# A change to a kernel

A Trainium2 kernel in Tile. Each change is traced through the code before it is run; then its result is given, and at the end why.

## The inputs

From the reference program:

~~~python
kernel_name = 'mk_decoder_postln_d1_seqx_r4_27f9b8'
~~~

The reference program's inputs, by name, type and shape:

~~~text
x: float32 [2, 1024, 256]
ctx_1024: float32 [2, 77, 256]
L0_attn_Wq: float32 [256, 1024]
L0_attn_Wk: float32 [256, 1024]
L0_attn_Wv: float32 [256, 1024]
L0_attn_Wo: float32 [1024, 256]
L0_attn_bo: float32 [256]
L0_xattn_w_q: float32 [256, 1024]
L0_xattn_w_k: float32 [256, 1024]
L0_xattn_w_v: float32 [256, 1024]
L0_xattn_w_o: float32 [1024, 256]
L0_ffn_w_r: float32 [256, 1]
L0_ffn_b_r: float32 [1]
L0_ffn_W1: float32 [256, 1024]
L0_ffn_b1: float32 [1024]
L0_ffn_W2: float32 [1024, 256]
L0_ffn_b2: float32 [256]
~~~

## The kernel

This version passes the check below. Parts that the changes do not touch are left out, as marked.

~~~python
from contextlib import ExitStack
import concourse.bass as bass
import concourse.tile as tile
from concourse import mybir
from concourse._compat import with_exitstack
from concourse.masks import make_causal_mask, make_identity, make_upper_triangular
F32 = mybir.dt.float32
U32 = mybir.dt.uint32
AF = mybir.ActivationFunctionType
ALU = mybir.AluOpType
AX = mybir.AxisListType
PSUM = bass.MemoryType.PSUM
DRAM = bass.MemoryType.DRAM
P, R32 = 128, 32
B, T, C = 2, 1024, 256
H, D = 16, 64
INNER = H * D
S = 77
FF = 1024
NT = T // P
NC = C // P
NP = INNER // P
NF = FF // P
NB = 512
KEEP = T // 2
SCALE = D**-0.5
EPS = 1e-5
MASKED = -1e30
# ... lines 29 to 52 left out
):
    nc = tc.nc
    V, A, G, TE = nc.vector, nc.scalar, nc.gpsimd, nc.tensor
    const = ctx.enter_context(tc.tile_pool(name="const", bufs=1))
    xpool = ctx.enter_context(tc.tile_pool(name="x", bufs=2))
    work = ctx.enter_context(tc.tile_pool(name="work", bufs=2))
    small = ctx.enter_context(tc.tile_pool(name="small", bufs=4))
    dram = ctx.enter_context(tc.tile_pool(name="dram", bufs=2, space=DRAM))
    turn = [0]
    def evacuate(dst, src):
        turn[0] ^= 1
        if turn[0]:
            V.tensor_copy(dst, src)
        else:
            A.copy(dst, src)
    ident = const.tile([P, P], F32)
    make_identity(nc, ident)
    causal = const.tile([P, P], F32)
    make_causal_mask(nc, causal, MASKED)
    neg_half = const.tile([P, 1], F32)
    G.memset(neg_half, -0.5)
    ones = const.tile([P, P], F32)
    G.memset(ones, 1.0)
    earlier = const.tile([P, P], F32)
    make_upper_triangular(nc, earlier, diag=False)
    place = const.tile([P, NT], F32)
    G.iota(place, [[P, NT]], 0, 1, allow_small_or_imprecise_dtypes=True)
    def load_wide(w, tag):
        t = wpool.tile([P, NC, INNER], F32, tag=tag, name=f"w_{tag}")
        nc.sync.dma_start(t, w.rearrange("(c p) n -> p c n", p=P))
        return t
    def load_tall(w):
        t = wpool.tile([P, NP, C], F32, tag="tall", name="w_tall", bufs=2)
        nc.sync.dma_start(t, w.rearrange("(c p) n -> p c n", p=P))
        return t
    def load_x(b):
        t = xpool.tile([P, NT, C + 1], F32, tag="x", name=f"x_{b}")
        nc.sync.dma_start(t[:, :, :C], x[b].rearrange("(t p) c -> p t c", p=P))
        G.iota(t[:, :, C], [[P, NT]], b * T, 1, allow_small_or_imprecise_dtypes=True)
        return t
    def transposed_tile(dst, src, i, pool):
        pt = pool.tile([P, NC, P], F32, tag="t", name="pt_x")
        for c in range(NC):
            TE.transpose(pt[:, c, :], src[:, i, c * P : (c + 1) * P], ident)
        evacuate(dst[:, :, i * P : (i + 1) * P], pt)
    def layernorm(dst, y):
        st = small.tile([P, 6], F32, tag="st", name="st")
        V.bn_stats(st, y)
        mv = small.tile([P, 2], F32, tag="mv", name="mv", bufs=8)
        V.bn_aggr(mv, st)
        ve = small.tile([P, 1], F32, tag="ve", name="ve", bufs=8)
        V.tensor_scalar(ve, mv[:, 1:2], EPS, None, ALU.add)
        rs = small.tile([P, 1], F32, tag="rs", name="rs", bufs=8)
        G.tensor_tensor(rs, ve, neg_half, ALU.pow)
        return lambda: V.tensor_scalar(dst, y, mv[:, 0:1], rs, ALU.subtract, ALU.mult)
    def project_tile(attn_t, cols, w, pool, tag):
        po = pool.tile([P, C], F32, tag=tag, name="po_proj")
        for c in range(NP):
            TE.matmul(po, attn_t[:, c, cols], w[:, c, :], start=(c == 0), stop=(c == NP - 1))
        return po
    bo = const.tile([P, C], F32)
    b2 = const.tile([P, C], F32)
    b_r = const.tile([P, 1], F32)
    b1 = const.tile([P, NF], F32)
    w_r = const.tile([P, C], F32)
    cx = const.tile([S, B, C], F32)
# ... lines 119 to 121 left out
    with (
        tc.tile_pool(name="early1", bufs=1) as e1,
        tc.tile_pool(name="early2", bufs=2) as e2,
        tc.tile_pool(name="self2", bufs=2) as s2,
        tc.tile_pool(name="self1", bufs=1) as s1,
        tc.tile_pool(name="ps_s", bufs=2, space=PSUM) as ps_s,
        tc.tile_pool(name="ring", bufs=4, space=PSUM) as ring,
    ):
        cos = e1.tile([P, T], F32, name="cos")
        sin = e1.tile([P, T], F32, name="sin")
        fence = s1.tile([P, T], F32, name="fence")
        G.memset(fence[:, : T - P], 0.0)
        G.tensor_copy(fence[:, T - P :], causal)
        wo = s1.tile([P, NP, C], F32, name="wo")
        p_t = s1.tile([P, (NT + 1) * NT, P], F32, name="pT")
        attn_d = [dram.tile([NP, P, T], F32, tag="attn", name="attn_d") for _ in range(B)]
        x_ts = {}
        xs = [xpool.tile([P, NT, C + 1], F32, tag="x", name="x_0")]
        def load(t, src):
            return lambda: nc.sync.dma_start(t, src)
        later = {
# ... lines 143 to 151 left out
        def turn_x(b, first, last):
            if b not in x_ts:
                x_ts[b] = e1.tile([P, NC, T], F32, tag="xT", name=f"xT_{b}")
            for i in range(first, last):
                transposed_tile(x_ts[b], xs[b], i, ring)
        swapped = lambda t: t.rearrange("(h two) i n -> h two (i n)", two=2)
        class Pair:
            def __init__(self, n):
                self.n, (self.b, self.hp) = n, keys[n]
                self.pp, self.raw, self.turned, self.p, self.spans = {}, {}, {}, {}, {}
                self.w = self.kq = self.v = self.out = None
            def weights(self):
                if self.w is not None:
                    return
                self.w = e2.tile([P, NC, 3, P], F32, tag="w", name="w_pair")
                cols = slice(self.hp * P, (self.hp + 1) * P)
                for i, w in enumerate((L0_attn_Wk, L0_attn_Wq, L0_attn_Wv)):
                    nc.sync.dma_start(self.w[:, :, i, :], w.rearrange("(c p) n -> p c n", p=P)[:, :, cols])
            def project(self, of, n):
                if self.kq is None:
                    self.kq = s2.tile([P, 2, T], F32, tag="kq", name="kq")
                toks = slice(n * NB, (n + 1) * NB)
                pp = self.pp[of, n] = ring.tile([P, NB], F32, tag="t", name="pp_kq")
                for c in range(NC):
                    TE.matmul(
                        pp, self.w[:, c, "kq".index(of), :], x_ts[self.b][:, c, toks],
                        start=(c == 0), stop=(c == NC - 1),
                    )
            def evacuated(self, of, n):
                if n not in self.raw:
                    self.raw[n] = e2.tile([P, 2, NB], F32, tag="raw", name="raw")
                A.copy(self.raw[n][:, "kq".index(of), :], self.pp[of, n])
            def swap(self, n):
                self.turned[n] = e2.tile([P, 2, NB], F32, tag="turned", name="turned")
                src, dst = swapped(self.raw[n]), swapped(self.turned[n])
                for i in range(2):
                    nc.sync.dma_start(dst[:, i, :], src[:, 1 - i, :])
            def twice(self, table, n):
                return table[:, n * NB : (n + 1) * NB].unsqueeze(1).to_broadcast([P, 2, NB])
            def cosine(self, n, E=G):
                E.tensor_tensor(self.kq[:, :, n * NB : (n + 1) * NB], self.raw[n], self.twice(cos, n), ALU.mult)
            def sine(self, n, E=G):
                E.tensor_tensor(self.turned[n], self.turned[n], self.twice(sin, n), ALU.mult)
            def rotated(self, n, E=G):
                dst = self.kq[:, :, n * NB : (n + 1) * NB]
                E.tensor_tensor(dst, dst, self.turned[n], ALU.add)
            def values(self, n):
                pv = self.pp["v", n] = ring.tile([P, NT // 2, P], F32, tag="t", name="pp_v")
                for i in range(NT // 2):
                    toks = slice((n + i) * P, (n + i + 1) * P)
                    for c in range(NC):
                        TE.matmul(
                            pv[:, i, :], x_ts[self.b][:, c, toks], self.w[:, c, 2, :],
                            start=(c == 0), stop=(c == NC - 1),
                        )
            def kept(self, n):
                if self.v is None:
                    self.v = e1.tile([P, NT, P], F32, tag="v", name="v")
                    self.v_d = dram.tile([R32, K4, P], F32, tag="v", name="v_d")
                A.copy(self.v[:, n : n + NT // 2, :], self.pp["v", n])
            def spread(self):
                for r in range(4):
                    nc.sync.dma_start(
                        self.v_d.rearrange("k (n r) d -> r k n d", r=4)[r], self.v[r * R32 : (r + 1) * R32, :, :]
                    )
            def copies(self):
                self.v4 = s1.tile([P, K4, P], F32, tag="v4", name="v4")
                for r in range(4):
                    nc.scalar.dma_start(self.v4[r * R32 : (r + 1) * R32, :, :], self.v_d)
            def scores(self, g):
                if g == 0:
                    self.sums = small.tile([P, 2, NT], F32, tag="sums", name="sums")
                spans, at = [], 0
                self.ps = [ps_s.tile([P, T], F32, tag="s", name="ps_scores") for _ in range(2)]
                for t in groups[g]:
                    end = at + (t + 1) * P
                    spans.append((t, slice(at, end)))
                    m = at
                    while m < end:
                        e = min(m - m % NB + NB, end)
                        for j in range(2):
                            rows = slice(j * D, (j + 1) * D)
                            TE.matmul(
                                self.ps[j][:, m:e], self.kq[rows, 1, t * P : (t + 1) * P],
                                self.kq[rows, 0, m - at : e - at], start=True, stop=True,
                            )
                        m = e
                    at = end
                self.spans[g] = spans
            def least(self, g, j):
                p = self.p[g, j] = s2.tile([P, T], F32, tag="p", name="p", bufs=5)
                neg = self.p[g, j, 0] = small.tile([P, len(groups[g])], F32, tag="neg", name="neg", bufs=6)
                for i, (t, span) in enumerate(self.spans[g]):
                    V.tensor_tensor_reduce(
                        p[:, span], self.ps[j][:, span], fence[:, T - (t + 1) * P :],
                        -SCALE, -MASKED, ALU.add, ALU.min, neg[:, i : i + 1],
                    )
            def exponentials(self, g, j):
                p, neg = self.p[g, j], self.p[g, j, 0]
                for i, (t, span) in enumerate(self.spans[g]):
                    A.activation(
                        p[:, span], p[:, span], AF.Exp, bias=neg[:, i : i + 1], scale=-1.0,
                        accum_out=self.sums[:, j, t : t + 1],
                    )
            def turn(self, g, j):
                for t, span in self.spans[g]:
                    first = (t, NT * (t + 1))[j]
                    step = (NT, 1)[j]
                    V.transpose(
                        p_t[:, first : first + t * step + 1 : step, :],
                        self.p[g, j][:, span].rearrange("p (n k) -> p n k", k=P),
                    )
            def sums_row(self):
                self.pr = ring.tile([2 * NT, P], F32, tag="t", name="pr_sums")
                TE.transpose(self.pr, self.sums.rearrange("p j t -> p (j t)"), ident)
            def inverse(self):
                self.inv = small.tile([2 * NT, P], F32, tag="inv", name="inv", bufs=2)
                V.reciprocal(self.inv, self.pr)
            def flat(self):
                self.inv_d = dram.tile([2, NT * P], F32, tag="inv", name="inv_d")
                nc.sync.dma_start(self.inv_d.rearrange("j (t q) -> (j t) q", q=P), self.inv)
            def along(self):
                self.over = s1.tile([P, NT, P], F32, tag="over", name="over")
                for j in range(2):
                    nc.sync.dma_start(
                        self.over[j * D : (j + 1) * D, :, :].rearrange("p t q -> p (t q)"),
                        self.inv_d[j, :].partition_broadcast(D),
                    )
            def output(self, n):
                if n == 0:
                    self.po = [ring.tile([P, NT, R32], F32, tag="t", name="po_self") for _ in range(4)]
# ... lines 283 to 295 left out
            def gathered(self, r):
                if self.out is None:
                    self.out = s2.tile([P, NT, P], F32, tag="out", name="out_pair")
                A.copy(self.out[:, :, r * R32 : (r + 1) * R32], self.po[r])
            def gathered_scaled(self, r):
                if self.out is None:
                    self.out = s2.tile([P, NT, P], F32, tag="out", name="out_pair")
                span = slice(r * R32, (r + 1) * R32)
                V.tensor_tensor(self.out[:, :, span], self.po[r], self.over[:, :, span], ALU.mult)
            def scaled(self):
                G.tensor_tensor(self.out, self.out, self.over, ALU.mult)
            def store(self):
                nc.sync.dma_start(
                    attn_d[self.b][self.hp], self.out.rearrange("p t q -> p (t q)")
                )
        class Closing:
            def __init__(self, b, i):
                self.b, self.i, self.y = b, i, None
            def load(self):
                i = self.i
                if self.b == 0:
                    self.n, at = NP, s2.tile([P, NP, P], F32, tag="at", name="attnT")
                else:
                    self.n, tag = NP - 1, ("raw", "turned", "raw", "turned", "at", "at")[i % 6]
                    at = (s2 if tag == "at" else e2).tile(
                        [P, NP, P] if tag == "at" else [P, 2, NB], F32, tag=tag, name="attnT"
                    )
                    if tag != "at":
                        at = at.rearrange("p i (c t) -> p (i c) t", t=P)
                self.at = at
                nc.sync.dma_start(
                    at[:, : self.n, :],
                    attn_d[self.b].rearrange("c p t -> p c t")[:, : self.n, i * P : (i + 1) * P],
                )
            def project(self):
                self.xb = work.tile([P, C], F32, tag="xb", name="xb", bufs=6)
                G.tensor_tensor(self.xb, xs[self.b][:, self.i, :C], bo, ALU.add)
                if (self.b, self.i) == (0, NT - 1):
                    self.po = ps_s.tile([P, T], F32, tag="s", name="po_proj")[:, :C]
                else:
                    self.po = ring.tile([P, C], F32, tag="t", name="po_proj")
                for c in range(NP):
                    of = self.at[:, c, :] if c < self.n else pairs[-1].out[:, self.i, :]
                    TE.matmul(self.po, of, wo[:, c, :], start=(c == 0), stop=(c == NP - 1))
            def keep(self):
                self.y = work.tile([P, C], F32, tag="y", name="y", bufs=6)
                A.copy(self.y, self.po)
                self.po = self.y
            def norm(self):
                if self.y is None:
                    self.y = work.tile([P, C], F32, tag="y", name="y", bufs=6)
                V.tensor_tensor(self.y, self.po, self.xb, ALU.add)
                self.finish = layernorm(xs[self.b][:, self.i, :C], self.y)
# ... lines 349 to 395 left out
        ending = """
# ... lines 397 to 399 left out
            15R00 15X11 15S2 14V6 14V7 15X10 15T20 15T21 14O0 15R01 15S3 14O3 5C 15R10 15l 15X21 13M 15T30 15X20
            15T31 15R11 15R21 15X30 15R20 15X31 15R30 14O1 13W 15S4 14Q 15T41 15T40 5U 15R31 14I 14O2 15X41
            15X40 6A 6C 15R40 15R41 15Q 15I 5Y 6U 15V0 14D 4Z 14B 6Y 15V1 15V2 15V3 7A 15V4 5Z 14M 15V5 7C 15V6
            6Z 14W 15D 15B 0f 1f 15V7 15O3 15O0 15O1 2f 15O2 0F 1F 0g 2F 0z 1g 1z 7U 2g 3f 2z 3F 3g 7Y 3z 4f 4F
            4g 7Z 5f 6f 7f 5F 6F 5g 6g 7F 4z 7g 5z 6z 7z
        """
        closings = [[Closing(b, i) for i in range(NT)] for b in range(B)]
# ... lines 407 to 412 left out
        def do(n, step):
            if (n, step) in done or not 0 <= n < (NT if step in closing else len(keys)):
                return
            if step in closing:
                b, act = closing[step]
                act(closings[b][n])
            elif step == "H":
                self_x.turn()
            elif step == "h":
                self_x.keep()
            else:
                if step[0] == "P" and n == NP and not any((n, s) in done for s, _ in steps if s[0] == "P"):
                    turn_x(1, 0, NT)
                if n == last and step[0] == "O":
                    pairs[n].gathered_scaled(int(step[1]))
                elif n == 0 and step in ("c0", "s0", "a0"):
                    {"c": pairs[0].cosine, "s": pairs[0].sine, "a": pairs[0].rotated}[step[0]](0, V)
                else:
                    acts[step[0]](pairs[n], step[1:])
                if step == "W":
                    for f in later.get(n, ()):
                        f()
            done.add((n, step))
        def follow(text):
            for item in text.split():
                step = item.lstrip("0123456789")
                do(int(item[: -len(step)]), step)
        class Second:
            def turn(self):
                self.pt = []
                for i in range(NH, NT, 2):
                    pt = ring.tile([P, NC, 2, P], F32, tag="t", name="pt_x")
                    for k in range(2):
                        for c in range(NC):
                            TE.transpose(pt[:, c, k, :], xs[0][:, i + k, c * P : (c + 1) * P], ident)
                    self.pt.append(pt)
            def keep(self):
                for i, pt in zip(range(NH, NT, 2), self.pt):
                    A.copy(
                        x_ts[0][:, :, i * P : (i + 2) * P], pt.rearrange("p c k q -> p c (k q)")
                    )
        NH = NT // 2
# ... lines 455 to 486 left out
    HS = H * S
    NK = -(-HS // P)
    wpool = ctx.enter_context(tc.tile_pool(name="weights", bufs=1))
    c1 = ctx.enter_context(tc.tile_pool(name="cross1", bufs=1))
    c2 = ctx.enter_context(tc.tile_pool(name="cross2", bufs=2))
    ps_x = ctx.enter_context(tc.tile_pool(name="ps_x", bufs=2, space=PSUM))
    ring = ctx.enter_context(tc.tile_pool(name="ring2", bufs=4, space=PSUM))
    wqk = c1.tile([P, NC, B, H, S], F32, name="wqk")
    packed = [c1.tile([P, NK, C], F32, name=f"packed_{b}") for b in range(B)]
    with tc.tile_pool(name="prepare", bufs=1) as c0:
        wk = load_wide(L0_xattn_w_k, "wk")
        wv = load_wide(L0_xattn_w_v, "wv")
        wq = load_wide(L0_xattn_w_q, "wq")
        wo = load_tall(L0_xattn_w_o)
        cx_t = c0.tile([P, NC, B, S], F32, name="cxT")
        for b in range(B):
            pt = ring.tile([P, NC, S], F32, tag="t", name="pt_cx")
            for c in range(NC):
                TE.transpose(pt[:, c, :], cx[:, b, c * P : (c + 1) * P], ident[:S, :S])
            evacuate(cx_t[:, :, b, :], pt)
        def context(w, name):
            t = c0.tile([P, NP, B, S], F32, name=name)
            for hp in range(NP):
                pk = ring.tile([P, B, S], F32, tag="t", name="pp_k2")
                for c in range(NC):
                    TE.matmul(
                        pk.rearrange("p b s -> p (b s)"),
                        w[:, c, hp * P : (hp + 1) * P],
                        cx_t[:, c, :, :].rearrange("p b s -> p (b s)"),
                        start=(c == 0), stop=(c == NC - 1),
                    )
                evacuate(t[:, hp, :, :], pk)
            return t
        k_t = context(wk, "kT")
        v_t = context(wv, "vT")
        wq_t = c0.tile([P, NP, C], F32, name="wqT")
        for h2 in range(0, NP, 2):
            pt = ring.tile([P, 2, C], F32, tag="t", name="pt_w")
            for i in range(2):
                for c in range(NC):
                    TE.transpose(
                        pt[:, i, c * P : (c + 1) * P], wq[:, c, (h2 + i) * P : (h2 + i + 1) * P], ident
                    )
            evacuate(wq_t[:, h2 : h2 + 2, :], pt)
        for c in range(NC):
            for h0 in range(0, NP, 3):
                n = min(3, NP - h0)
                pa = ps_x.tile([P, 2, NB], F32, tag="sx", name="ps_wqk")
                for i in range(n):
                    for j in range(2):
                        rows = slice(j * D, (j + 1) * D)
                        TE.matmul(
                            pa[:, j, i * B * S : (i + 1) * B * S], wq_t[rows, h0 + i, c * P : (c + 1) * P],
                            k_t[rows, h0 + i, :, :].rearrange("p b s -> p (b s)"), start=True, stop=True,
                        )
                for b in range(B):
                    dst = wqk[:, c, b, 2 * h0 : 2 * (h0 + n), :].rearrange("p (n j) s -> p j n s", j=2)
                    of = pa[:, :, : n * B * S].rearrange("p j (n b s) -> p j n b s", n=n, b=B)[:, :, :, b, :]
                    if b == 0:
                        V.tensor_scalar(dst, of, SCALE, None, ALU.mult)
                    else:
                        A.mul(dst, of, SCALE)
        vo_d = dram.tile([B, HS, C], F32, tag="vo", name="vo_d", bufs=1)
        for b in range(B):
            vo = c0.tile([S, H, C], F32, name=f"vo_{b}")
            for h0 in range(0, NP, 2):
                pb = ps_x.tile([S, 2, 2, C], F32, tag="sx", name="ps_vo")
                for i in range(2):
                    for j in range(2):
                        rows = slice(j * D, (j + 1) * D)
                        TE.matmul(pb[:, j, i, :], v_t[rows, h0 + i, b, :], wo[rows, h0 + i, :], start=True, stop=True)
                for i in range(2):
                    evacuate(vo[:, 2 * (h0 + i) : 2 * (h0 + i) + 2, :], pb[:, :, i, :])
            nc.sync.dma_start(vo_d[b].rearrange("(h s) c -> s h c", s=S), vo)
        full = HS // P
        for b, t in enumerate(packed):
            nc.sync.dma_start(t[:, :full, :], vo_d[b, : full * P, :].rearrange("(k p) c -> p k c", p=P))
            nc.sync.dma_start(t[: HS - full * P, full, :], vo_d[b, full * P :, :])
        w1 = load_wide(L0_ffn_W1, "wk")
        w2 = load_tall(L0_ffn_W2)
    HH = H // 2
    Q = HH // 2
    NK2 = KEEP // P
    fp = ctx.enter_context(tc.tile_pool(name="ffn", bufs=2))
    f1 = ctx.enter_context(tc.tile_pool(name="ffn1", bufs=1))
    rows = out.rearrange("b t c -> (b t) c")
    sync = mybir.DependencyInfo(mybir.DependencyClass.Sync, mybir.DependencyReason.DATA)
    def disjoint(ins, group):
        tc.declare_no_dep(ins.ins, group=group, reason="other rows")
        tc.add_to_no_dep_group(group, ins.ins)
        return ins.ins
    class Router:
        def __init__(self, b):
            self.b, self.x2, self.scattered = b, x1s[b], []
            self.route = fp.tile([P, NT], F32, tag="route", name="route")
            self.count = fp.tile([P, NT], F32, tag="count", name="count")
            self.sums = [fp.tile([P, 4 + NT], F32, tag=f"sum{i}", name="sums") for i in range(4)]
            for t in self.sums:
                G.memset(t, 0.0)
            self.every = f1.tile([P, T], F32, tag="every", name="every")
            self.comp = dram.tile([T, C + 1], F32, tag="comp", name="comp")
        def weigh(self, i):
            dead = fp.tile([P, C], F32, tag="dead", name="dead")
            V.tensor_tensor_reduce(
                dead, self.x2[:, i, :C], w_r, 1.0, b_r, ALU.mult, ALU.add, self.route[:, i : i + 1]
            )
        def spread(self, first, last):
            for m in range(first, last, 4):
                e = min(m + 4, last)
                pt = ring.tile([P, 4, P], F32, tag="t", name="pt_r")
                for i in range(m, e):
                    TE.transpose(pt[:, i - m, :], self.route[:, i : i + 1].to_broadcast([P, P]), ident)
                A.copy(self.every[:, m * P : e * P], pt[:, : e - m, :].rearrange("p i n -> p (i n)"))
        def reach(self, i, first, last):
            dead = fp.tile([P, T], F32, tag="reach", name="reach")
            V.tensor_scalar(
                dead[:, : (last - first) * P], self.every[:, first * P : last * P], self.route[:, i : i + 1],
                self.count[:, i : i + 1] if first else 0.0, ALU.is_ge, ALU.add,
                accum_out=self.count[:, i : i + 1],
            )
        def select(self):
            s0, s1, s2, s3 = self.sums
            V.tensor_scalar(s0[:, 4:], self.count, KEEP - 0.5, None, ALU.is_lt)
            for src, dst, n in ((s0, s1, 1), (s1, s2, 2), (s2, s3, 4)):
                V.tensor_tensor(dst[:, 4:], src[:, 4:], src[:, 4 - n : 4 + NT - n], ALU.add)
        def slots(self):
            s0, s3 = self.sums[0], self.sums[3]
            pp = ring.tile([P, NT + 1], F32, tag="t", name="pp_slot")
            TE.matmul(pp, ones, s3[:, 3:], start=True, stop=False)
            TE.matmul(pp[:, :NT], earlier, s0[:, 4:], start=False, stop=True)
            self.above = fp.tile([P, NT + 1], F32, tag="above", name="above")
            V.tensor_copy(self.above, pp)
            ahead, number = self.above[:, :NT], self.above[:, NT : NT + 1]
            rest = fp.tile([P, NT], F32, tag="rest", name="rest")
            V.scalar_tensor_tensor(rest, place, number, ahead, ALU.add, ALU.subtract)
            less = fp.tile([P, NT], F32, tag="less", name="less")
            V.tensor_tensor(less, ahead, rest, ALU.subtract)
            V.tensor_tensor(less, less, s0[:, 4:], ALU.mult)
            self.slot = fp.tile([P, NT], U32, tag="slot", name="slot")
            V.tensor_tensor(self.slot, rest, less, ALU.add)
        def scatter(self, first, last):
            for i in range(first, last):
                ins = G.indirect_dma_start(
                    self.comp[:, :], bass.IndirectOffsetOnAxis(ap=self.slot[:, i : i + 1], axis=0),
                    self.x2[:, i, :], None,
                )
                self.scattered.append(disjoint(ins, f"comp{self.b}"))
        def load(self):
            self.left = fp.tile([P, NK2], U32, tag="left", name="left")
            V.tensor_scalar(self.left, place[:, :NK2], self.above[:, NT : NT + 1], None, ALU.is_ge)
            self.kept, self.rows = [], []
            for h in range(2):
                t = f1.tile([P, NK2, C + 1], F32, tag=f"kept{h}", name="kept")
                ins = nc.sync.dma_start(
                    t, self.comp[h * KEEP : (h + 1) * KEEP, :].rearrange("(j p) c -> p j c", p=P)
                )
                for of in self.scattered:
                    tc.add_manual_dep(ins.ins, of.name, sync, reason="all rows are there")
                self.kept.append(t)
        def numbers(self):
            for t in self.kept:
                r = fp.tile([P, NK2], U32, tag="rows", name="rows", bufs=4)
                V.tensor_copy(r, t[:, :, C])
                self.rows.append(r)
        def write(self, h, j, z):
            ins = G.indirect_dma_start(
                rows, bass.IndirectOffsetOnAxis(ap=self.rows[h][:, j : j + 1], axis=0), z, None
            )
            disjoint(ins, "out")
        def turn(self):
            self.x_t = f1.tile([P, NC, KEEP], F32, tag="x2T", name="x2T")
            for j in range(NK2):
                pt = ring.tile([P, NC, P], F32, tag="t", name="pt_x")
                for c in range(NC):
                    TE.transpose(pt[:, c, :], self.kept[0][:, j, c * P : (c + 1) * P], ident)
                A.copy(self.x_t[:, :, j * P : (j + 1) * P], pt)
        def hidden(self, f0):
            if f0 == 0:
                self.h_t = f1.tile([P, NF, KEEP], F32, tag="h", name="hT")
            ph = ps_x.tile([P, 2, NB], F32, tag="sx", name="pp_h")
            for f in (f0, f0 + 1):
                for c in range(NC):
                    TE.matmul(
                        ph[:, f - f0, :], w1[:, c, f * P : (f + 1) * P], self.x_t[:, c, :],
                        start=(c == 0), stop=(c == NC - 1),
                    )
            for f in (f0, f0 + 1):
                A.activation(self.h_t[:, f, :], ph[:, f - f0, :], AF.Gelu, bias=b1[:, f : f + 1])
        def layer(self, j):
            po = ring.tile([P, C], F32, tag="t", name="po_ffn")
            for f in range(NF):
                TE.matmul(
                    po, self.h_t[:, f, j * P : (j + 1) * P], w2[:, f, :], start=(f == 0), stop=(f == NF - 1)
                )
            x2 = self.kept[0][:, j, :C]
            y = fp.tile([P, C], F32, tag="yf", name="y", bufs=5)
            V.tensor_tensor(y, po, b2, ALU.add)
            V.copy_predicated(y, self.left[:, j : j + 1].to_broadcast([P, C]), x2)
            V.tensor_tensor(y, y, x2, ALU.add)
            return self.finish(0, j, y)
        def finish(self, h, j, y):
            last = layernorm(y, y)
            def write():
                last()
                self.write(h, j, y)
            return write
        def skipped(self, j):
            x2 = self.kept[1][:, j, :C]
            y = fp.tile([P, C], F32, tag="yf", name="y", bufs=5)
            V.tensor_tensor(y, x2, x2, ALU.add)
            return self.finish(1, j, y)
    routers = [Router(b) for b in range(B)]
    class Tile_:
        def __init__(self, b, i):
            self.b, self.i = b, i
            self.x1 = x1s[b][:, i, :C]
        def turn(self):
            self.x_t = c2.tile([P, NC, P], F32, tag="x1T", name="x1T")
            pt = ring.tile([P, NC, P], F32, tag="t", name="pt_x")
            for c in range(NC):
                TE.transpose(pt[:, c, :], self.x1[:, c * P : (c + 1) * P], ident)
            A.copy(self.x_t, pt)
        def scores(self, hh):
            if hh == 0:
                self.e = c2.tile([P, H, S], F32, tag="e", name="e")
            ps = ps_x.tile([P, 2, NB], F32, tag="sx", name="ps_cross")
            for g in range(2):
                h = hh * HH + g * Q
                for c in range(NC):
                    TE.matmul(
                        ps[:, g, : Q * S], self.x_t[:, c, :],
                        wqk[:, c, self.b, h : h + Q, :].rearrange("p h s -> p (h s)"),
                        start=(c == 0), stop=(c == NC - 1),
                    )
            sc = ps[:, :, : Q * S].rearrange("p g (h s) -> p g h s", h=Q)
            top = small.tile([P, 2, Q], F32, tag="top2", name="top2")
            V.tensor_reduce(top, sc, AX.X, ALU.max, negate=True)
            e = self.e[:, hh * HH : (hh + 1) * HH, :]
            V.tensor_tensor(
                e.rearrange("p (g h) s -> p g h s", g=2), sc,
                top.unsqueeze(3).to_broadcast([P, 2, Q, S]), ALU.add,
            )
            A.activation(e, e, AF.Exp)
        def weights(self, hh):
            e = self.e[:, hh * HH : (hh + 1) * HH, :]
            sums = small.tile([P, HH], F32, tag="sums2", name="sums2")
            V.tensor_reduce(sums, e, AX.X, ALU.add)
            inv = small.tile([P, HH], F32, tag="inv2", name="inv2")
            V.reciprocal(inv, sums)
            G.tensor_tensor(e, e, inv.unsqueeze(2).to_broadcast([P, HH, S]), ALU.mult)
        def transposes(self):
            self.p_t = c2.tile([P, NK, P], F32, tag="pT2", name="pT2")
            e = self.e.rearrange("p h s -> p (h s)")
            for m in range(0, NK, 4):
                n = min(4, NK - m)
                pt = ring.tile([P, 4, P], F32, tag="t", name="pt_p2")
# ... lines 743 to 750 left out
        def output(self):
            po = ring.tile([P, C], F32, tag="t", name="po_cross")
            for k in range(NK):
                w = min(P, HS - k * P)
                TE.matmul(po, self.p_t[:w, k, :], packed[self.b][:w, k, :], start=(k == 0), stop=(k == NK - 1))
            y = work.tile([P, C], F32, tag="y", name="y", bufs=6)
            V.tensor_tensor(y, po, self.x1, ALU.add)
            last = layernorm(self.x1, y)
            def close():
                last()
                routers[self.b].weigh(self.i)
            return close
    tiles = [Tile_(b, i) for b in range(B) for i in range(NT)]
    r0, r1 = routers
    L = NT - 2
    def reaches(r, tiles_, first, last):
        for i in tiles_:
            r.reach(i, first, last)
    def reached(r):
        reaches(r, range(L), L, NT)
        reaches(r, range(L, NT), 0, NT)
        r.select()
    midway = {
        L + 1: lambda: r0.spread(0, L), NT + 1: lambda: r0.spread(L, NT), NT + 3: r0.slots,
        NT + L + 1: lambda: (r0.turn(), r1.spread(0, L)),
    }
    at_end = {
        NT - 1: lambda: reaches(r0, range(0, 3), 0, L), NT: lambda: reaches(r0, range(3, L), 0, L),
        NT + 1: lambda: reaches(r0, range(L), L, NT),
        NT + 2: lambda: (reaches(r0, range(L, NT), 0, NT), r0.select()),
        NT + 3: lambda: r0.scatter(0, 4), NT + 4: lambda: r0.scatter(4, NT), NT + 5: r0.load,
        NT + 6: r0.numbers, NT + 7: lambda: (r0.hidden(0), reaches(r1, range(L), 0, L)),
    }
    with tc.manual_schedule(engines={TE.engine, V.engine, A.engine}):
        tiles[0].turn()
        tiles[1].turn()
        for hh in range(2):
            tiles[0].scores(hh)
        for hh in range(2):
            tiles[0].weights(hh)
        for s in range(B * NT + 1):
            if s + 1 < B * NT:
# ... lines 793 to 826 left out
_INS = [
# ... lines 828 to 831 left out
def _rope_tables():
    import numpy as np
    inv_freq = np.float32(1.0) / np.float32(10000.0) ** (np.arange(0, D, 2, dtype=np.float32) / np.float32(D))
    ang = np.arange(T, dtype=np.float32)[:, None] * inv_freq[None, :].astype(np.float32)
    cos = np.repeat(np.cos(ang).T, 2, axis=0)
    sin = np.repeat(np.sin(ang).T, 2, axis=0)
    sin[0::2] *= -1
    two = lambda a: np.ascontiguousarray(np.concatenate([a, a]).astype(np.float32))
    return {"rope_cos": two(cos), "rope_sin": two(sin)}
def kernel(**inputs):
# ... lines 842 to 847 left out
    for name, a in given.items():
        arrays[f"in_{name}_dram"] = a
        args.append(nc.dram_tensor(f"in_{name}_dram", a.shape, mybir.dt.from_np(a.dtype), kind="ExternalInput").ap())
    args.append(nc.dram_tensor("out_0_dram", (B, T, C), F32, kind="ExternalOutput").ap())
# ... lines 852 to 856 left out
~~~

## The check

Each version is built for the chip and then run in the instruction-level simulator with its race detector on. The run must end, and the outputs must be finite and agree with the reference within bounds. A version can fail by a data race, a semaphore race, a deadlock, NaN or inf, wrong values, a read of memory that it has not written, or a refusal by the build. The simulator fills memory that was never written with NaN and refuses most reads of bytes that still belong to an earlier tile. Tile gives a tile its slot at its first write; tiles of one tag take their slots in the order in which the code first writes them, while other ready work may be reordered; a deadlock over slots is found when the kernel is built.

## Change 1, to the kernel above

~~~diff
--- before.py
+++ after.py
@@ -82,7 +82,7 @@
         nc.sync.dma_start(t, w.rearrange("(c p) n -> p c n", p=P))
         return t
     def load_tall(w):
-        t = wpool.tile([P, NP, C], F32, tag="tall", name="w_tall", bufs=2)
+        t = wpool.tile([P, NP, C], F32, tag="tall", name="w_tall")
         nc.sync.dma_start(t, w.rearrange("(c p) n -> p c n", p=P))
         return t
     def load_x(b):
@@ -119,16 +119,18 @@
     keys = [(b, hp) for b in range(B) for hp in range(NP)]
     groups = [(3, 1, 0), (4, 2), (5,), (6,), (7,)]
     K4 = T // R32
+    early = ctx.enter_context(ExitStack())
+    e1 = early.enter_context(tc.tile_pool(name="early1", bufs=1, side="right"))
+    e2 = early.enter_context(tc.tile_pool(name="early2", bufs=2, side="right"))
     with (
-        tc.tile_pool(name="early1", bufs=1) as e1,
-        tc.tile_pool(name="early2", bufs=2) as e2,
         tc.tile_pool(name="self2", bufs=2) as s2,
         tc.tile_pool(name="self1", bufs=1) as s1,
         tc.tile_pool(name="ps_s", bufs=2, space=PSUM) as ps_s,
         tc.tile_pool(name="ring", bufs=4, space=PSUM) as ring,
     ):
-        cos = e1.tile([P, T], F32, name="cos")
-        sin = e1.tile([P, T], F32, name="sin")
+        cx_t = e1.tile([P, NC, B, S], F32, name="cxT")
+        cos = e1.tile([P, T], F32, tag="cos", name="cos")
+        sin = e1.tile([P, T], F32, tag="sin", name="sin")
         fence = s1.tile([P, T], F32, name="fence")
         G.memset(fence[:, : T - P], 0.0)
         G.tensor_copy(fence[:, T - P :], causal)
@@ -312,20 +314,22 @@
             def __init__(self, b, i):
                 self.b, self.i, self.y = b, i, None
             def load(self):
-                i = self.i
+                i, n = self.i, 1
                 if self.b == 0:
                     self.n, at = NP, s2.tile([P, NP, P], F32, tag="at", name="attnT")
                 else:
-                    self.n, tag = NP - 1, ("raw", "turned", "raw", "turned", "at", "at")[i % 6]
-                    at = (s2 if tag == "at" else e2).tile(
-                        [P, NP, P] if tag == "at" else [P, 2, NB], F32, tag=tag, name="attnT"
-                    )
-                    if tag != "at":
-                        at = at.rearrange("p i (c t) -> p (i c) t", t=P)
-                self.at = at
+                    self.n, n = NP - 1, (2, 0, 2, 0, 1, 1, 2, 0)[i]
+                    if n == 0:
+                        self.at = closings[1][i - 1].whole[:, :, P:]
+                        return
+                    if n == 2:
+                        at = s2.tile([P, 2, T], F32, tag="kq", name="attnT").rearrange("p i (c t) -> p (i c) t", t=2 * P)
+                    else:
+                        at = s2.tile([P, NP, P], F32, tag="at", name="attnT")
+                self.whole, self.at = at, at[:, :, :P]
                 nc.sync.dma_start(
                     at[:, : self.n, :],
-                    attn_d[self.b].rearrange("c p t -> p c t")[:, : self.n, i * P : (i + 1) * P],
+                    attn_d[self.b].rearrange("c p t -> p c t")[:, : self.n, i * P : (i + n) * P],
                 )
             def project(self):
                 self.xb = work.tile([P, C], F32, tag="xb", name="xb", bufs=6)
@@ -399,8 +403,8 @@
             15S0 13B 15w 15s1 15T01 15a1 14V0 15T00 15X01 14V1 14V2 5A 12W 15S1 14V3 14V4 15T10 15T11 15X00 14V5
             15R00 15X11 15S2 14V6 14V7 15X10 15T20 15T21 14O0 15R01 15S3 14O3 5C 15R10 15l 15X21 13M 15T30 15X20
             15T31 15R11 15R21 15X30 15R20 15X31 15R30 14O1 13W 15S4 14Q 15T41 15T40 5U 15R31 14I 14O2 15X41
-            15X40 6A 6C 15R40 15R41 15Q 15I 5Y 6U 15V0 14D 4Z 14B 6Y 15V1 15V2 15V3 7A 15V4 5Z 14M 15V5 7C 15V6
-            6Z 14W 15D 15B 0f 1f 15V7 15O3 15O0 15O1 2f 15O2 0F 1F 0g 2F 0z 1g 1z 7U 2g 3f 2z 3F 3g 7Y 3z 4f 4F
+            15X40 6A 6C 15R40 15R41 15Q 15I 5Y 6U 0N 15V0 14D 4Z 14B 6Y 15V1 15V2 15V3 7A 15V4 5Z 14M 15V5 7C 0n 15V6
+            6Z 14W 15D 15B 0f 1f 15V7 15O3 15O0 15O1 2f 15O2 0F 1F 0g 2F 0z 1g 1z 7U 1N 2g 3f 2z 3F 3g 7Y 3z 4f 4F
             4g 7Z 5f 6f 7f 5F 6F 5g 6g 7F 4z 7g 5z 6z 7z
         """
         closings = [[Closing(b, i) for i in range(NT)] for b in range(B)]
@@ -420,6 +424,10 @@
                 self_x.turn()
             elif step == "h":
                 self_x.keep()
+            elif step == "N":
+                load_cross(n)
+            elif step == "n":
+                turn_context()
             else:
                 if step[0] == "P" and n == NP and not any((n, s) in done for s, _ in steps if s[0] == "P"):
                     turn_x(1, 0, NT)
@@ -437,6 +445,31 @@
             for item in text.split():
                 step = item.lstrip("0123456789")
                 do(int(item[: -len(step)]), step)
+        half = INNER // 2
+        wide, tall = {}, []
+        def load_cross(n):
+            if n == 0:
+                wide["k"] = [e1.tile([P, NC, INNER], F32, tag="xT", name="w_k2")]
+                wide["q"] = [e2.tile([P, NC, half], F32, tag="turned", name="w_q2") for _ in range(2)]
+                todo = (("k", L0_xattn_w_k), ("q", L0_xattn_w_q))
+            else:
+                wide["v"] = [e2.tile([P, NC, half], F32, tag="raw", name="w_v2") for _ in range(2)]
+                tall.extend(e1.tile([P, NP // 2, C], F32, tag=tag, name="w_o2") for tag in ("cos", "sin"))
+                todo = (("v", L0_xattn_w_v),)
+            for name, w in todo:
+                at = 0
+                for t in wide[name]:
+                    m = t.shape[2]
+                    nc.scalar.dma_start(t, w.rearrange("(c p) n -> p c n", p=P)[:, :, at : at + m])
+                    at += m
+            for i, t in enumerate(tall):
+                nc.scalar.dma_start(t, L0_xattn_w_o.rearrange("(c p) n -> p c n", p=P)[:, i * NP // 2 : (i + 1) * NP // 2, :])
+        def turn_context():
+            pt = ps_s.tile([P, T], F32, tag="s", name="pt_cx")[:, : NC * B * S].rearrange("p (c b s) -> p c b s", c=NC, b=B)
+            for b in range(B):
+                for c in range(NC):
+                    TE.transpose(pt[:, c, b, :], cx[:, b, c * P : (c + 1) * P], ident[:S, :S])
+            A.copy(cx_t, pt)
         class Second:
             def turn(self):
                 self.pt = []
@@ -486,89 +519,82 @@
         x1s = xs
     HS = H * S
     NK = -(-HS // P)
-    wpool = ctx.enter_context(tc.tile_pool(name="weights", bufs=1))
-    c1 = ctx.enter_context(tc.tile_pool(name="cross1", bufs=1))
-    c2 = ctx.enter_context(tc.tile_pool(name="cross2", bufs=2))
-    ps_x = ctx.enter_context(tc.tile_pool(name="ps_x", bufs=2, space=PSUM))
-    ring = ctx.enter_context(tc.tile_pool(name="ring2", bufs=4, space=PSUM))
+    def pool(name, bufs, **more):
+        return ctx.enter_context(tc.tile_pool(name=name, bufs=bufs, reuse_waits="tile", **more))
+    c1 = pool("cross1", 1)
+    c2 = pool("cross2", 2)
+    ps_x = pool("ps_x", 2, space=PSUM)
+    ring = pool("ring2", 4, space=PSUM)
     wqk = c1.tile([P, NC, B, H, S], F32, name="wqk")
     packed = [c1.tile([P, NK, C], F32, name=f"packed_{b}") for b in range(B)]
-    with tc.tile_pool(name="prepare", bufs=1) as c0:
-        wk = load_wide(L0_xattn_w_k, "wk")
-        wv = load_wide(L0_xattn_w_v, "wv")
-        wq = load_wide(L0_xattn_w_q, "wq")
-        wo = load_tall(L0_xattn_w_o)
-        cx_t = c0.tile([P, NC, B, S], F32, name="cxT")
-        for b in range(B):
-            pt = ring.tile([P, NC, S], F32, tag="t", name="pt_cx")
+    vo_d = dram.tile([B, HS, C], F32, tag="vo", name="vo_d", bufs=1)
+    class Prepare:
+        def __init__(self):
+            self.held = ExitStack()
+            self.pool = self.held.enter_context(tc.tile_pool(name="prepare", bufs=1, reuse_waits="tile"))
+        def context(self, of):
+            t = self.pool.tile([P, NP, B, S], F32, name=f"{of}T")
+            for h2 in range(0, NP, 2):
+                pk = ring.tile([P, 2, B, S], F32, tag="t", name=f"pp_{of}2")
+                for i in range(2):
+                    w, hp = wide[of], h2 + i
+                    m = NP // len(w)
+                    for c in range(NC):
+                        TE.matmul(
+                            pk[:, i, :, :].rearrange("p b s -> p (b s)"),
+                            w[hp // m][:, c, hp % m * P : (hp % m + 1) * P],
+                            cx_t[:, c, :, :].rearrange("p b s -> p (b s)"),
+                            start=(c == 0), stop=(c == NC - 1),
+                        )
+                evacuate(t[:, h2 : h2 + 2, :, :], pk)
+            return t
+        def turn(self):
+            self.wq_t = self.pool.tile([P, NP, C], F32, name="wqT")
+            for h2 in range(0, NP, 2):
+                pt = ring.tile([P, 2, C], F32, tag="t", name="pt_w")
+                w = wide["q"][h2 * 2 // NP]
+                for i in range(2):
+                    hp = (h2 + i) % (NP // 2)
+                    for c in range(NC):
+                        TE.transpose(pt[:, i, c * P : (c + 1) * P], w[:, c, hp * P : (hp + 1) * P], ident)
+                evacuate(self.wq_t[:, h2 : h2 + 2, :], pt)
+        def fold_keys(self, k_t):
             for c in range(NC):
-                TE.transpose(pt[:, c, :], cx[:, b, c * P : (c + 1) * P], ident[:S, :S])
-            evacuate(cx_t[:, :, b, :], pt)
-        def context(w, name):
-            t = c0.tile([P, NP, B, S], F32, name=name)
-            for hp in range(NP):
-                pk = ring.tile([P, B, S], F32, tag="t", name="pp_k2")
-                for c in range(NC):
+                for h0 in range(0, NP, 3):
+                    n = min(3, NP - h0)
+                    pa = ps_x.tile([P, 2, NB], F32, tag="sx", name="ps_wqk")
+                    for i in range(n):
+                        for j in range(2):
+                            rows = slice(j * D, (j + 1) * D)
+                            TE.matmul(
+                                pa[:, j, i * B * S : (i + 1) * B * S], self.wq_t[rows, h0 + i, c * P : (c + 1) * P],
+                                k_t[rows, h0 + i, :, :].rearrange("p b s -> p (b s)"), start=True, stop=True,
+                            )
+                    for b in range(B):
+                        dst = wqk[:, c, b, 2 * h0 : 2 * (h0 + n), :].rearrange("p (n j) s -> p j n s", j=2)
+                        of = pa[:, :, : n * B * S].rearrange("p j (n b s) -> p j n b s", n=n, b=B)[:, :, :, b, :]
+                        if b == 0:
+                            V.tensor_scalar(dst, of, SCALE, None, ALU.mult)
+                        else:
+                            A.mul(dst, of, SCALE)
+        def fold_values(self, v_t, b):
+            vo = self.pool.tile([S, H, C], F32, name=f"vo_{b}")
+            for h0 in range(NP):
+                pb = ring.tile([S, 2, C], F32, tag="t", name="ps_vo")
+                for j in range(2):
+                    rows = slice(j * D, (j + 1) * D)
                     TE.matmul(
-                        pk.rearrange("p b s -> p (b s)"),
-                        w[:, c, hp * P : (hp + 1) * P],
-                        cx_t[:, c, :, :].rearrange("p b s -> p (b s)"),
-                        start=(c == 0), stop=(c == NC - 1),
-                    )
-                evacuate(t[:, hp, :, :], pk)
-            return t
-        k_t = context(wk, "kT")
-        v_t = context(wv, "vT")
-        wq_t = c0.tile([P, NP, C], F32, name="wqT")
-        for h2 in range(0, NP, 2):
-            pt = ring.tile([P, 2, C], F32, tag="t", name="pt_w")
-            for i in range(2):
-                for c in range(NC):
-                    TE.transpose(
-                        pt[:, i, c * P : (c + 1) * P], wq[:, c, (h2 + i) * P : (h2 + i + 1) * P], ident
-                    )
-            evacuate(wq_t[:, h2 : h2 + 2, :], pt)
-        for c in range(NC):
-            for h0 in range(0, NP, 3):
-                n = min(3, NP - h0)
-                pa = ps_x.tile([P, 2, NB], F32, tag="sx", name="ps_wqk")
-                for i in range(n):
-                    for j in range(2):
-                        rows = slice(j * D, (j + 1) * D)
-                        TE.matmul(
-                            pa[:, j, i * B * S : (i + 1) * B * S], wq_t[rows, h0 + i, c * P : (c + 1) * P],
-                            k_t[rows, h0 + i, :, :].rearrange("p b s -> p (b s)"), start=True, stop=True,
-                        )
-                for b in range(B):
-                    dst = wqk[:, c, b, 2 * h0 : 2 * (h0 + n), :].rearrange("p (n j) s -> p j n s", j=2)
-                    of = pa[:, :, : n * B * S].rearrange("p j (n b s) -> p j n b s", n=n, b=B)[:, :, :, b, :]
-                    if b == 0:
-                        V.tensor_scalar(dst, of, SCALE, None, ALU.mult)
-                    else:
-                        A.mul(dst, of, SCALE)
-        vo_d = dram.tile([B, HS, C], F32, tag="vo", name="vo_d", bufs=1)
-        for b in range(B):
-            vo = c0.tile([S, H, C], F32, name=f"vo_{b}")
-            for h0 in range(0, NP, 2):
-                pb = ps_x.tile([S, 2, 2, C], F32, tag="sx", name="ps_vo")
-                for i in range(2):
-                    for j in range(2):
-                        rows = slice(j * D, (j + 1) * D)
-                        TE.matmul(pb[:, j, i, :], v_t[rows, h0 + i, b, :], wo[rows, h0 + i, :], start=True, stop=True)
-                for i in range(2):
-                    evacuate(vo[:, 2 * (h0 + i) : 2 * (h0 + i) + 2, :], pb[:, :, i, :])
+                        pb[:, j, :], v_t[rows, h0, b, :], tall[h0 * 2 // NP][rows, h0 % (NP // 2), :],
+                        start=True, stop=True,
+                    )
+                A.copy(vo[:, 2 * h0 : 2 * h0 + 2, :], pb)
+            full = HS // P
             nc.sync.dma_start(vo_d[b].rearrange("(h s) c -> s h c", s=S), vo)
-        full = HS // P
-        for b, t in enumerate(packed):
-            nc.sync.dma_start(t[:, :full, :], vo_d[b, : full * P, :].rearrange("(k p) c -> p k c", p=P))
-            nc.sync.dma_start(t[: HS - full * P, full, :], vo_d[b, full * P :, :])
-        w1 = load_wide(L0_ffn_W1, "wk")
-        w2 = load_tall(L0_ffn_W2)
+            nc.sync.dma_start(packed[b][:, :full, :], vo_d[b, : full * P, :].rearrange("(k p) c -> p k c", p=P))
+            nc.sync.dma_start(packed[b][: HS - full * P, full, :], vo_d[b, full * P :, :])
     HH = H // 2
     Q = HH // 2
     NK2 = KEEP // P
-    fp = ctx.enter_context(tc.tile_pool(name="ffn", bufs=2))
-    f1 = ctx.enter_context(tc.tile_pool(name="ffn1", bufs=1))
     rows = out.rearrange("b t c -> (b t) c")
     sync = mybir.DependencyInfo(mybir.DependencyClass.Sync, mybir.DependencyReason.DATA)
     def disjoint(ins, group):
@@ -695,7 +721,6 @@
             y = fp.tile([P, C], F32, tag="yf", name="y", bufs=5)
             V.tensor_tensor(y, x2, x2, ALU.add)
             return self.finish(1, j, y)
-    routers = [Router(b) for b in range(B)]
     class Tile_:
         def __init__(self, b, i):
             self.b, self.i = b, i
@@ -761,7 +786,6 @@
                 routers[self.b].weigh(self.i)
             return close
     tiles = [Tile_(b, i) for b in range(B) for i in range(NT)]
-    r0, r1 = routers
     L = NT - 2
     def reaches(r, tiles_, first, last):
         for i in tiles_:
@@ -770,26 +794,46 @@
         reaches(r, range(L), L, NT)
         reaches(r, range(L, NT), 0, NT)
         r.select()
-    midway = {
-        L + 1: lambda: r0.spread(0, L), NT + 1: lambda: r0.spread(L, NT), NT + 3: r0.slots,
-        NT + L + 1: lambda: (r0.turn(), r1.spread(0, L)),
-    }
-    at_end = {
-        NT - 1: lambda: reaches(r0, range(0, 3), 0, L), NT: lambda: reaches(r0, range(3, L), 0, L),
-        NT + 1: lambda: reaches(r0, range(L), L, NT),
-        NT + 2: lambda: (reaches(r0, range(L, NT), 0, NT), r0.select()),
-        NT + 3: lambda: r0.scatter(0, 4), NT + 4: lambda: r0.scatter(4, NT), NT + 5: r0.load,
-        NT + 6: r0.numbers, NT + 7: lambda: (r0.hidden(0), reaches(r1, range(L), 0, L)),
-    }
     with tc.manual_schedule(engines={TE.engine, V.engine, A.engine}):
+        first = Prepare()
+        k_t = first.context("k")
+        first.turn()
         tiles[0].turn()
         tiles[1].turn()
+        first.fold_keys(k_t)
+        v_t = first.context("v")
         for hh in range(2):
             tiles[0].scores(hh)
+        first.fold_values(v_t, 0)
         for hh in range(2):
             tiles[0].weights(hh)
+        for hh in range(2):
+            tiles[1].scores(hh)
+        first.fold_values(v_t, 1)
+        for hh in range(2):
+            tiles[1].weights(hh)
+        first.held.close()
+        early.close()
+        fp = pool("ffn", 2)
+        f1 = pool("ffn1", 1)
+        wpool = pool("weights", 1)
+        w1 = load_wide(L0_ffn_W1, "wk")
+        w2 = load_tall(L0_ffn_W2)
+        routers = [Router(b) for b in range(B)]
+        r0, r1 = routers
+        midway = {
+            L + 1: lambda: r0.spread(0, L), NT + 1: lambda: r0.spread(L, NT), NT + 3: r0.slots,
+            NT + L + 1: lambda: (r0.turn(), r1.spread(0, L)),
+        }
+        at_end = {
+            NT - 1: lambda: reaches(r0, range(0, 3), 0, L), NT: lambda: reaches(r0, range(3, L), 0, L),
+            NT + 1: lambda: reaches(r0, range(L), L, NT),
+            NT + 2: lambda: (reaches(r0, range(L, NT), 0, NT), r0.select()),
+            NT + 3: lambda: r0.scatter(0, 4), NT + 4: lambda: r0.scatter(4, NT), NT + 5: r0.load,
+            NT + 6: r0.numbers, NT + 7: lambda: (r0.hidden(0), reaches(r1, range(L), 0, L)),
+        }
         for s in range(B * NT + 1):
-            if s + 1 < B * NT:
+            if 1 < s + 1 < B * NT:
                 for hh in range(2):
                     tiles[s + 1].scores(hh)
                 for hh in range(2):
~~~

### Trace

1. Hunks in order.
- `load_tall`: tag "tall" loses `bufs=2`, so one slot in `wpool`.
- `e1`, `e2` move to the stack `early` (side "right") and outlive the self-attention block; `cx_t` joins `e1`; `cos`, `sin` get explicit tags.
- `Closing.load`: batch 1 uses tags "kq" and "at" of `s2`, no longer "raw" and "turned"; two token tiles per DMA.
- `ending`: new steps `0N`, `0n`, `1N`; `do` dispatches them.
- `load_cross`: cross weights go into tags "xT", "turned", "raw", "cos", "sin". `turn_context`: transposes into a `ps_s` tile of tag "s".
- Pools get `reuse_waits="tile"`; `Prepare` holds `context`, `turn`, `fold_keys`, `fold_values`; `pb` becomes `ring.tile([S, 2, C])`.
- `fp`, `f1`, `wpool`, routers, `midway`, `at_end` move into the manual schedule; the loop starts scores at tile 2.

Lines 349-395, 397-399, 407-412, 455-486 and 793-826 are left out, and so are parts of `output` and `transposes`.

2. Tag "tall". After the change `load_tall` has one caller, `w2 = load_tall(L0_ffn_W2)`. One tile needs one slot.

3. `Closing.load`, batch 1, n = (2,0,2,0,1,1,2,0).
- i=0: the "kq" tile [P,2,1024] is viewed with t=256, so c=4, shape [P,8,256]. The DMA writes `at[:, :7, :]` from tokens 0:256, and the shapes agree.
- i=1: `whole[:, :, P:]` holds tokens 128:256, chunks 0..6 written. `project` reads `self.at[:, c, :]` only for `c < self.n` = 7.
- i=4: "at" tile [P,8,128], tokens 512:640.
- i=6: third "kq" tile, tokens 768:1024; i=7 reads its second half.
- The order `0f 1f`, `2f ... 3f`, `6f 7f` defines `whole` before use.
- Slots: "kq" has 2. `0f` needs the slot of pair 14, `2f` that of pair 15 (last read at `15S4`), and `6f` that of `0f`, read last by `1F`, which precedes `6f`. No cycle appears.

4. `load_cross(0)`. `w_k2` is [P,2,1024], the same 8 KiB as `xT_b` ([P,NC,T]). It waits on the one "xT" slot, held by `x_ts[1]`, whose last readers are `project` and `values` of pair 15. No such step is evident in the printed text after `0N`; the step table is left out. `w_q2` is two tiles [P,2,512] in the two "turned" slots, last read by `rotated` (`15a1`, early in the text). Columns are 0:512 and 512:1024. `tall` is still empty at n=0, so its loop does nothing.

5. `load_cross(1)`. The two `w_v2` tiles take both "raw" slots, no longer used by closings. `w_o2` is [P,4,256] fp32, 4096 B, equal to `cos` [P,1024]. The slice `i * NP // 2` gives 0:4 and 4:8. All are plain fp32 copies from the ScalarE queue. Their later readers depend on them through Tile's tile tracking.

6. `turn_context`. `pt` uses NC·B·S = 308 columns = 1232 B, inside the first bank of the two-bank "s" tile. Each transpose writes [128,77] at columns 0, 154, 77, 231. All four read partitions 0:77, so one row position serves them. Each overwrites and nothing accumulates. `A.copy(cx_t, pt)` writes the whole of `cx_t` before `context` reads it. Slot: "s" has 2, and `7C` of batch 0 takes one just before `0n`. The other was held by score tiles whose readers `15X40`, `15X41` come earlier. `7U` releases the first later.

7. `context`. `pk` is [P,2,2,77] = 1232 B, one bank. For "k", `len(w)`=1 and m=8, so hp=7 reads columns 896:1024. For "v", m=4, and hp=5 reads `w[1]` columns 128:256, that is global 640:768. Is group i=0 spoiled by the `start` of group i=1? The Trainium skill, PSUM — Partial Sum Buffer, states that the first matmul of a group clears bits, not data, and that matmuls complete in program order. Group 0 ends with c=1 before group 1 starts, so its sum stands.

8. `turn`. h2=0,2 pick `wide["q"][0]`, and h2=4,6 pick `[1]`. For h2=6, i=1, hp=3 gives global columns 896:1024, matching head pair 7. `fold_keys` keeps `pa` [P,2,512]: j=0 lies at byte 0 and j=1 at byte 2048, so each row half has a bank to itself.

9. `fold_values`, banks. In the old code `pb` was [S,2,2,C] indexed `pb[:, j, i, :]`. The stride of j was 2·256·4 = 2048 B, so j=0 wrote one bank and j=1 the next. The new `pb = ring.tile([S, 2, C])` is 2·256·4 = 2048 B, exactly one bank.
- h0=0, j=0: `v_t[0:64, 0, b, :]` against `tall[0][0:64, 0, :]` writes bytes 0:1024.
- h0=0, j=1: operands at partitions 64:128 write bytes 1024:2048.
- h0=4 uses `tall[1]` chunk 0 and h0=7 uses `tall[1]` chunk 3, with the same layout.

Both outputs cover partitions 0:77, so quadrants 0 to 2 of the same bank. Do the two matmuls overlap? The Trainium skill, TensorE: Matmul & The Clock Gate, states that the row tile comes from the operands' start partition, and that matmuls in different row groups run concurrently, starting a few ns apart. K=64 at partition 0 and K=64 at partition 64 are different row tiles. The two instructions are neighbours on TensorE, with no other instruction in the `j` loop. They write disjoint columns with `start=True, stop=True`, so neither reads the other's data. Tile gives two TensorE instructions queue order only, which does not keep row tiles apart. The Trainium skill, PSUM — Partial Sum Buffer, states that different row tiles must not access one bank at the same time, that software has to synchronise them, and that such writes raise a collision at 4 or more columns. Here each writes 256. No printed line places a wait between them, so this is a PSUM bank conflict, on all 8 trips of both batches.

10. Rest of `fold_values`. The values would otherwise agree: head 2·h0+j lands in `vo[:, 2*h0+j, :]`. HS=1232 and full=9, so the tail is 80 rows. `packed[b]` is loaded after the write of `vo_d[b]`, tracked on the DRAM tile, and `Tile_.output` reads only `[:w]`.

11. Moved pools. `fp`, `f1`, `wpool` and `routers` are bound before their first call, since `weigh` runs in the loop. Scores of tile 1 now run before the loop and `1 < s + 1` skips them there. `self.e` has 2 slots for tiles 0 and 1. PSUM holds `ps_x` 2×2 banks plus `ring` 4 = 8, unchanged. The SBUF total, now with `early` live beside `prepare`, cannot be formed with lines left out. The effects of `side` and `reuse_waits` are not shown.

12. Weighing. The slot reuse in steps 3 to 6 closes on printed order. A build refusal for space or pool order remains possible but rests on nothing printed. The fault of step 9 follows from shapes alone and occurs on every schedule, first at h0=0 of `first.fold_values(v_t, 0)`. The forecast is a PSUM bank conflict between two row-tile matmuls.

Verdict before the run: it fails with a data race (chance of passing: 10 in 100).

### Result

The version failed with a data race.

~~~text
PsumBankConflict: PSUM bank conflict (core 0): PE WRITE(ps_vo_7714) and the earlier PE WRITE(ps_vo_7714) both use PSUM bank 6, partitions 0-31, and nothing orders them: the earlier instruction is PE instruction #4945 and engine PE is only synchronized with PE instructions through #4924. PSUM collision: two Tensor Engine matmuls from different row tiles (stationary operands at SBUF partitions 0 and 64, tiling mode 64x128) write the same PSUM bank quadrant (partitions 0-76 and 0-76) without ordering. The PE array runs different row tiles of one tiling mode concurrently; on trn2 this is NRT error 1004 (PSUM_COLLISION) at 4 or more fp32 columns per matmul and silently wrong sums at 1-2 columns.
Prior Instruction I-7715 :  PE Matmult wait:S[DVE_49]>=632 out=[dt.float32@ps_vo_7714_set:[[512, 77], [1, 256]]] in=[dt.float32@w_o2_7390_set:[[1024, 64], [1, 256]], dt.float32@vT_7669_set:[[1232, 64], [1, 77]]] start_tensor_calc=True stop_tensor_calc=True tile_size=(64, 128) tile_position=(0, 0) 
Current Instruction I-7716 :  PE Matmult out=[dt.float32@ps_vo_7714_set+256:[[512, 77], [1, 256]]] in=[dt.float32@w_o2_7390_set+65536:[[1024, 64], [1, 256]], dt.float32@vT_7669_set+78848:[[1232, 64], [1, 77]]] start_tensor_calc=True stop_tensor_calc=True tile_size=(64, 128) tile_position=(64, 0)  update:S[PE_49]+=2
~~~

## Trying a fix

Step 9 found this: I-7715 and I-7716 are the j=0 and j=1 matmuls into ps_vo_7714, at offsets 0 and +256 of bank 6, tile positions (0, 0) and (64, 0). A repair needs one bank per j, as `pa` has in `fold_keys`.

~~~diff
--- before.py
+++ after.py
@@ -581,12 +581,12 @@
             vo = self.pool.tile([S, H, C], F32, name=f"vo_{b}")
             for h0 in range(NP):
-                pb = ring.tile([S, 2, C], F32, tag="t", name="ps_vo")
+                pb = ps_x.tile([S, 2, NB], F32, tag="sx", name="ps_vo")
                 for j in range(2):
                     rows = slice(j * D, (j + 1) * D)
                     TE.matmul(
-                        pb[:, j, :], v_t[rows, h0, b, :], tall[h0 * 2 // NP][rows, h0 % (NP // 2), :],
+                        pb[:, j, :C], v_t[rows, h0, b, :], tall[h0 * 2 // NP][rows, h0 % (NP // 2), :],
                         start=True, stop=True,
                     )
-                A.copy(vo[:, 2 * h0 : 2 * h0 + 2, :], pb)
+                A.copy(vo[:, 2 * h0 : 2 * h0 + 2, :], pb[:, :, :C])
             full = HS // P
             nc.sync.dma_start(vo_d[b].rearrange("(h s) c -> s h c", s=S), vo)
~~~

With NB = 512 fp32 columns per j, the two row tiles write different banks, and the next user of a slot waits for the copy. The tile has the size of the other "sx" tiles, so PSUM stays at 8 banks. The two "sx" slots are now shared with the scores, but every release comes earlier in program order. What remains is a second fault in the moved pools or the early loads, hidden so far; passing is likely. Chance of passing: 82 in 100.

The patched version passed the check.

The run confirms that a bank for each `j` removes the conflict, and that the moved pools and early loads hid no second fault that the check sees; the patched version was not run on a chip. The try says that a repair needs one bank per `j`; that is too strict, since a wait between the two matmuls would also order them. With the patch `fold_values` no longer uses the four `ring` slots but shares the two "sx" slots with the scores.

## Why change 1 failed

The deciding rule is in the Trainium skill, PSUM — Partial Sum Buffer: different row tiles may not access one bank at the same time, and software must order them. The kernel before the change had the same row-split matmuls, protected by `pb[:, j, i, :]` on `[S, 2, 2, C]`, where `j` stepped 2048 B into another bank. A chip would be harmed: that page reports error 1004 at this width.

The trace in hindsight. Step 9 decided it, by the real cause. The summary in step 1 is too broad where it says two token tiles per DMA: for i=4 and i=5 of batch 1, `n` is 1 and the DMA brings one. One clause of step 6 is false: `15X40` and `15X41` are not readers of the score tiles. In the printed lines only `least` reads `self.ps` after the matmuls; `exponentials` and `turn` read the SBUF tile `p` that `least` makes, so the order T, X, R in the printed text points to `15T41` and `15T40` as those readers. They too come before `0n`, so the slot conclusion of step 6 is unchanged. Steps 3, 4 and 6 rested on the left-out step table for the meaning of step letters and for the last readers of slots. Step 11 left SBUF space, `side` and `reuse_waits` open; the build accepted the failing version, and the patched version differs from it in `fold_values` alone and passed, so those doubts and the slot reuse close in the simulator. The operand offsets in the message fix the trip: I-7715 reads `vT` at offset 0 and I-7716 at 78848 = 64·1232, the start of partition 64, so it is h0=0 of batch 0, as step 12 said.

To carry over. When a change reshapes or shrinks a PSUM tile written by matmuls from different row tiles of one tiling mode (operands that start at different partitions, such as 0 and 64), compute the byte stride of the index that selects the row tile: where the outputs share a 32-partition quadrant, they must land in different 2 KiB banks, or have a wait or an explicit drain between them.
